# A change to a kernel

A Trainium2 kernel in Tile for eight cores. Each change is traced through the code before it is run; then its result is given, and at the end why.

## The inputs

The reference program's inputs, by name, type and shape, before any split over the cores:

~~~text
L0_attn_in_features: bfloat16 [2, 2048, 256]
L0_attn_q_proj_weight: bfloat16 [256, 256]
L0_attn_k_proj_weight: bfloat16 [256, 256]
L0_attn_v_proj_weight: bfloat16 [256, 256]
L0_attn_o_proj_weight: bfloat16 [256, 256]
L0_ffn_router_DE: bfloat16 [256, 8]
L0_ffn_w_in_shared_FD: bfloat16 [512, 256]
L0_ffn_w_out_shared_DF: bfloat16 [256, 512]
L0_ffn_w_swiglu_FD: bfloat16 [512, 256]
L0_ffn_w_in_eDF: bfloat16 [8, 256, 512]
L0_ffn_w_swiglu_eDF: bfloat16 [8, 256, 512]
L0_ffn_w_out_eFD: bfloat16 [8, 512, 256]
L1_attn_W: bfloat16 [512, 256]
L1_ffn_W1: bfloat16 [1024, 256]
L1_ffn_b1: bfloat16 [1024]
L1_ffn_W2: bfloat16 [256, 1024]
L1_ffn_b2: bfloat16 [256]
~~~

## The kernel

This version passes the check below.

~~~python
import concourse.bass as bass
import concourse.tile as tile
from concourse import mybir
from concourse.masks import make_identity
BF = mybir.dt.bfloat16
F32 = mybir.dt.float32
F16 = mybir.dt.float16
AF = mybir.ActivationFunctionType
OP = mybir.AluOpType
AX = mybir.AxisListType
GROUPS = [list(range(8))]
NEG = -1e30
EPS = 1e-5
SLACK = 200.0
CAP = 64
SAFE = 72.0
NB = 4
def input_shard_spec():
    return {
        "L0_attn_in_features": ("core_a", None, None),
        "L0_attn_q_proj_weight": (("core_b", "hbm"), None),
        "L0_attn_k_proj_weight": (("core_b", "hbm"), None),
        "L0_attn_v_proj_weight": (("core_b", "hbm"), None),
    }
class K:
    def __init__(self, tc, ins, outs, slow=False):
        self.tc, self.nc, self.ins, self.out = tc, tc.nc, ins, outs[0]
        self.slow = slow
        self.cap = 128 if slow else CAP
        self.dq = tc.nc.scalar if slow else tc.nc.sync
    def wt(self, shape, dtype=F32):
        return self.pw.tile(shape, dtype, name="w", tag="w")
    def setup(self):
        nc, tc, ins = self.nc, self.tc, self.ins
        cp = self.cp
        xf = ins["L0_attn_in_features"][:, :, :].rearrange("b s d -> (b s) d")
        self.xf = xf
        self.xall = [self.sp.tile([128, 4, 256], BF, name=f"xall{i}", tag="n2", bufs=5) for i in range(4)]
        wq = cp.tile([64, 256], BF, name="wq")
        wk = cp.tile([64, 256], BF, name="wk")
        wv = cp.tile([64, 256], BF, name="wv")
        nc.scalar.dma_start(out=wq[:], in_=ins["L0_attn_q_proj_weight"][:, :])
        nc.scalar.dma_start(out=wk[:], in_=ins["L0_attn_k_proj_weight"][:, :])
        nc.scalar.dma_start(out=wv[:], in_=ins["L0_attn_v_proj_weight"][:, :])
        for i in range(4):
            self.dq.dma_start(out=self.xall[i][:],
                              in_=xf[512 * i:512 * i + 512, :].rearrange("(n p) d -> p n d", p=128))
        self.own = (self.dq.partition_id() % 4) * 128
        self.g_pe = (nc.tensor.partition_id() // 4) * 4
        self.g_dve = (nc.vector.partition_id() // 4) * 4
        self.ident = cp.tile([128, 128], BF, name="ident")
        make_identity(nc, self.ident[:])
        self.ones = cp.tile([128, 128], BF, name="ones")
        nc.vector.memset(self.ones[:], 1.0)
        self.onesf = cp.tile([128, 128], F32, name="onesf")
        nc.vector.memset(self.onesf[:], 1.0)
        self.mhalf = cp.tile([128, 4], F32, name="mhalf")
        nc.vector.memset(self.mhalf[:], -0.5)
        self.before = cp.tile([128, 128], BF, name="before")
        nc.gpsimd.affine_select(out=self.before[:], in_=self.ones[:], compare_op=OP.is_ge, fill=0.0,
                                base=-1, pattern=[[1, 128]], channel_multiplier=-1)
        self.slot = cp.tile([128, self.cap], BF, name="slot")
        ps = self.wt([128, self.cap])
        nc.tensor.matmul(ps[:], lhsT=self.ones[:], rhs=self.before[:, 0:self.cap], start=True, stop=True)
        nc.vector.tensor_scalar(out=self.slot[:], in0=ps[:], scalar1=1.0, scalar2=None, op0=OP.add)
        self.used = cp.tile([128, 8], F32, name="used")
        nc.vector.memset(self.used[:], 0.0)
        self.selT = cp.tile([128, 4], BF, name="selT")
        nc.vector.tensor_copy(self.selT[:], self.ident[:].rearrange("p (h j) -> p h j", j=32)[:, :, 16])
        if self.slow:
            self.kone = cp.tile([128, 1], F32, name="kone")
            nc.vector.tensor_reduce(out=self.kone[:], in_=self.selT[:], axis=AX.X, op=OP.add)
            self.negq = cp.tile([128, 128], BF, name="negq")
            self.negk = cp.tile([128, 128], BF, name="negk")
            for m, a in ((self.negq, -1), (self.negk, 1)):
                nc.gpsimd.memset(m[:], 0.0)
                nc.gpsimd.affine_select(out=m[:], in_=m[:], compare_op=OP.is_ge, fill=NEG, base=0,
                                        pattern=[[a, 128]], channel_multiplier=-a)
        else:
            self.hsel = cp.tile([128, 4], BF, name="hsel")
            nc.vector.tensor_reduce(out=self.hsel[:], in_=self.ident[:].rearrange("p (h j) -> p h j", j=32),
                                    axis=AX.X, op=OP.max)
            self.smax = cp.tile([4, 4, 2], F32, name="smax")
            self.bound = cp.tile([128, 4], F32, name="bound")
            self.alpha = cp.tile([128, 4], F32, name="alpha")
        self.wqT = cp.tile([128, 2, 2, 128], BF, name="wqT")
        self.wkT = cp.tile([128, 2, 128], BF, name="wkT")
        self.wvT = cp.tile([128, 2, 64], BF, name="wvT")
        nc.vector.memset(self.wqT[:], 0.0)
        nc.vector.memset(self.wkT[:], 0.0)
        for w, dst, sc in ((wq, self.wqT, 0.25), (wk, self.wkT, 1.0), (wv, self.wvT, 1.0)):
            ps = self.wt([128, 2, 64], BF)
            for k in range(2):
                nc.tensor.transpose(ps[:, k, :], w[:, 128 * k:128 * k + 128], self.ident[:64, :64])
            if dst is self.wvT:
                nc.scalar.activation(dst[:], ps[:], AF.Copy)
            elif dst is self.wkT:
                nc.scalar.activation(
                    dst[:].rearrange("p k (h j) -> p k h j", j=32)[:, :, :, 0:16],
                    ps[:].rearrange("p k (h j) -> p k h j", j=16), AF.Copy, scale=sc)
            else:
                for v in range(2):
                    nc.scalar.activation(
                        dst[:, :, v, :].rearrange("p k (g j) -> p k g j", j=64)[:, :, :, 32 * v:32 * v + 16],
                        ps[:].rearrange("p k (g v j) -> p k g v j", v=2, j=16)[:, :, :, v, :], AF.Copy, scale=sc)
        self.qT = [cp.tile([128, 2, 512], BF, name=f"qT{i}") for i in range(4)]
        self.kT = [cp.tile([128, 512], BF, name=f"kT{i}") for i in range(4)]
        self.On = cp.tile([128, 8, 128], BF, name="On")
        nc.vector.memset(self.On[:], 0.0)
        self.va = [cp.tile([128, 4, 4, 32], BF, name=f"va{i}") for i in range(4)]
        for i in range(4):
            nc.vector.memset(self.va[i][:, :, :, 16:32], 1.0)
    def load_weights(self):
        nc, cp, ins = self.nc, self.cp, self.ins
        wo = cp.tile([128, 2, 256], BF, name="wo")
        self.dq.dma_start(out=wo[:], in_=ins["L0_attn_o_proj_weight"][:, :].rearrange("(k p) v -> p k v", p=128))
        router = cp.tile([128, 2, 8], BF, name="router")
        self.dq.dma_start(out=router[:], in_=ins["L0_ffn_router_DE"][:, :].rearrange("(k p) e -> p k e", p=128))
        self.router = router
        self.win, self.wsw, self.wout = [], [], []
        for e in range(8):
            a = cp.tile([128, 2, 512], BF, name=f"win{e}")
            b = cp.tile([128, 2, 512], BF, name=f"wsw{e}")
            c = cp.tile([128, 4, 256], BF, name=f"wout{e}")
            self.dq.dma_start(out=a[:], in_=ins["L0_ffn_w_in_eDF"][e, :, :].rearrange("(k p) f -> p k f", p=128))
            self.dq.dma_start(out=b[:], in_=ins["L0_ffn_w_swiglu_eDF"][e, :, :].rearrange("(k p) f -> p k f", p=128))
            self.dq.dma_start(out=c[:], in_=ins["L0_ffn_w_out_eFD"][e, :, :].rearrange("(k p) d -> p k d", p=128))
            self.win.append(a)
            self.wsw.append(b)
            self.wout.append(c)
        wsi = self.sp.tile([128, 4, 256], BF, name="wsi", tag="n2", bufs=5)
        wss = self.sp.tile([128, 4, 256], BF, name="wss", tag="n2", bufs=5)
        wso = self.sp.tile([128, 2, 512], BF, name="wso", tag="n2", bufs=5)
        self.dq.dma_start(out=wsi[:], in_=ins["L0_ffn_w_in_shared_FD"][:, :].rearrange("(k p) d -> p k d", p=128))
        self.dq.dma_start(out=wss[:], in_=ins["L0_ffn_w_swiglu_FD"][:, :].rearrange("(k p) d -> p k d", p=128))
        self.dq.dma_start(out=wso[:], in_=ins["L0_ffn_w_out_shared_DF"][:, :].rearrange("(k p) f -> p k f", p=128))
        self.wk1 = cp.tile([128, 2, 256], BF, name="wk1")
        wv1 = self.sp.tile([128, 2, 256], BF, name="wv1", tag="n2", bufs=5)
        W = ins["L1_attn_W"]
        self.dq.dma_start(out=self.wk1[:], in_=W[0:256, :].rearrange("(k p) d -> p k d", p=128))
        self.dq.dma_start(out=wv1[:], in_=W[256:512, :].rearrange("(k p) d -> p k d", p=128))
        w1 = self.sp.tile([128, 8, 256], BF, name="w1", tag="n4", bufs=2)
        w2 = self.sp.tile([128, 2, 1024], BF, name="w2", tag="n4", bufs=2)
        self.b1 = cp.tile([8, 128], BF, name="b1")
        self.b2 = cp.tile([1, 256], BF, name="b2")
        self.dq.dma_start(out=w1[:], in_=ins["L1_ffn_W1"][:, :].rearrange("(k p) d -> p k d", p=128))
        self.dq.dma_start(out=w2[:], in_=ins["L1_ffn_W2"][:, :].rearrange("(k p) f -> p k f", p=128))
        self.dq.dma_start(out=self.b1[:], in_=ins["L1_ffn_b1"][:].rearrange("(o f) -> o f", o=8))
        self.dq.dma_start(out=self.b2[:], in_=ins["L1_ffn_b2"][:].rearrange("(o f) -> o f", o=1))
        yield 14000.0
        wop = self.sp.tile([128, 2, 16, 32], BF, name="wop", tag="hT", bufs=1)
        nc.gpsimd.memset(wop[:], 0.0)
        for k in range(2):
            nc.gpsimd.tensor_copy(wop[:, k, :, 0:16], wo[:, k, :].rearrange("p (h j) -> p h j", j=16))
        self.woT = cp.tile([128, 4, 256], BF, name="woT")
        yield self.v("pool", 2000)
        ps = self.wt([128, 4, 256], BF)
        for g in range(4):
            for k in range(2):
                nc.tensor.transpose(ps[:, g, 128 * k:128 * k + 128],
                                    wop[:, k, 4 * g:4 * g + 4, :].rearrange("p h j -> p (h j)"), self.ident[:])
        nc.vector.tensor_copy(self.woT[:], ps[:])
        self.events["wo"] = self.v("dve", 662, self.pe(8 * 66))
        yield 26000.0
        def transposed(src, nk, cols, name, thr=None):
            dst = cp.tile([128, cols // 128, nk * 128], BF, name=name)
            n = cols // 128
            per = min(n, max(1, 1024 // (nk * 128)))
            for c0 in range(0, n, per):
                ps = self.wt([128, per, nk * 128], BF)
                for c in range(c0, c0 + per):
                    for k in range(nk):
                        nc.tensor.transpose(ps[:, c - c0, 128 * k:128 * k + 128],
                                            src[:, k, 128 * c:128 * c + 128], self.ident[:])
                d = dst[:, c0:c0 + per, :]
                if thr is None:
                    nc.vector.tensor_copy(d, ps[:])
                    r = self.v("dve", 662, self.pe(8 * 66))
                else:
                    b = self.sp.tile([128, per, nk * 128], BF, name="qb", tag="qb", bufs=1)
                    nc.vector.tensor_scalar(out=b[:], in0=ps[:], scalar1=thr[:, 1:2], scalar2=None, op0=OP.is_lt)
                    nc.vector.scalar_tensor_tensor(out=d, in0=ps[:], scalar=thr[:, 0:1], in1=b[:],
                                                   op0=OP.is_gt, op1=OP.subtract)
                    r = self.v("dve", 2000, self.pe(8 * 66))
                self.wr = r
                yield r
            return dst
        self.wsiT = yield from transposed(wsi, 4, 256, "wsiT")
        self.wssT = yield from transposed(wss, 4, 256, "wssT")
        self.wsoT = yield from transposed(wso, 2, 512, "wsoT")
        self.events["shared"] = self.wr
        self.wv1T = yield from transposed(wv1, 2, 256, "wv1T")
        self.events["l1w"] = self.wr
        for nm, w in (("1", w1), ("2", w2)):
            wf = w[:].rearrange("p a b -> p (a b)")
            sa = cp.tile([128, 4], F32, name="as" + nm)
            for q in range(4):
                nc.vector.tensor_reduce(out=sa[:, q:q + 1], in_=wf[:, 512 * q:512 * q + 512], axis=AX.X, op=OP.add,
                                        apply_absolute_value=True)
                yield self.v("dve", 600)
            ps = self.wt([128, 4])
            nc.tensor.matmul(ps[:], lhsT=self.onesf[:], rhs=sa[:], start=True, stop=True)
            thr = cp.tile([128, 2], F32, name="thr" + nm)
            tot = cp.tile([128, 1], F32, name="tot" + nm)
            nc.vector.tensor_reduce(out=tot[:], in_=ps[:], axis=AX.X, op=OP.add)
            nc.vector.tensor_scalar(out=thr[:, 0:1], in0=tot[:], scalar1=0.5 / 262144.0, scalar2=0.5 * EPS,
                                    op0=OP.mult, op1=OP.add)
            nc.vector.tensor_scalar(out=thr[:, 1:2], in0=thr[:, 0:1], scalar1=-1.0, scalar2=None, op0=OP.mult)
            yield self.v("dve", 210, self.pe(60))
            if nm == "1":
                self.w1T = yield from transposed(w, 8, 256, "w1T", thr)
            else:
                self.w2T = yield from transposed(w, 2, 1024, "w2T", thr)
        self.events["ffnw"] = self.wr
    def masks(self):
        nc, cp = self.nc, self.cp
        yield 30000.0
        pidp = nc.gpsimd.partition_id()
        off = (3 - (pidp % 4)) * 128
        t1 = self.sp.tile([128, 896], BF, name="t1", tag="hT", bufs=1)
        t2 = self.sp.tile([128, 896], BF, name="t2", tag="xe", bufs=1)
        nc.gpsimd.memset(t1[:], 0.0)
        nc.gpsimd.memset(t2[:], 0.0)
        nc.gpsimd.affine_select(out=t1[:], in_=t1[:], compare_op=OP.is_ge, fill=NEG, base=384,
                                pattern=[[-1, 896]], channel_multiplier=1)
        a = t2[:].rearrange("p (r t) -> p r t", t=128)
        nc.gpsimd.affine_select(out=a, in_=a, compare_op=OP.is_ge, fill=NEG, base=384,
                                pattern=[[-128, 7], [1, 128]], channel_multiplier=-1)
        yield self.v("pool", 3000)
        self.m1 = cp.tile([128, 512], BF, name="m1")
        self.m2 = cp.tile([128, 512], BF, name="m2")
        nc.gpsimd.tensor_copy(self.m1[:], t1[:, bass.ds(off, 512)])
        nc.gpsimd.tensor_copy(self.m2[:], t2[:, bass.ds(off, 512)])
        self.events["masks"] = self.v("pool", 1200)
    def v(self, eng, dur, after=0.0):
        s = max(self.clk[eng], after)
        self.clk[eng] = s + dur
        return s + dur + {"pe": 200.0, "act": 200.0, "dve": 140.0, "pool": 200.0}[eng]
    def pe(self, dur, after=0.0, tiles="full"):
        if self.clk["pe"] < 18000:
            dur *= 1.6
        if tiles != self.tiles:
            dur += 109
            self.tiles = tiles
        return self.v("pe", dur, after)
    def sched(self, threads, until=None):
        live = self.live = self.live + [[p, g, 0.0, None] for p, g in threads]
        while live and until not in self.events:
            best = None
            now = self.clk["pe"]
            for th in live:
                if th[3] is not None:
                    if th[3] not in self.events:
                        continue
                    th[2] = max(th[2], self.events[th[3]])
                    th[3] = None
                key = (0, th[0]) if th[2] <= now else (1, th[2], th[0])
                if best is None or key < best[0]:
                    best = (key, th)
            assert best is not None, "no thread can go on"
            th = best[1]
            self.clk["pe"] = max(now, th[2])
            r = next(th[1], self)
            if r is self:
                live.remove(th)
            elif isinstance(r, str):
                th[3] = r
            else:
                th[2] = r + SLACK
    def qkv(self, i):
        nc, sp, lp = self.nc, self.sp, self.lp
        x = self.xall[i]
        st = sp.tile([128, 4, 6], F32, name="lst", bufs=2)
        mv = sp.tile([128, 4, 2], F32, name="lmv", bufs=2)
        rs = sp.tile([128, 4], F32, name="lrs", bufs=2)
        late = [None, "3", "2", "1"][i]
        if i:
            yield "start%d" % i
            both = lp.tile([128, 2, 1024], BF, name="xx", tag="xTA" + late)
            xn = both[:, 0, :].rearrange("p (t d) -> p t d", t=4)
            xnT = both[:, 1, :].rearrange("p (k t) -> p k t", k=2)
        else:
            xn = sp.tile([128, 4, 256], BF, name="lxn", tag="lxn", bufs=1)
            xnT = sp.tile([128, 2, 512], BF, name="lxnT", tag="lxnT", bufs=1)
            xn, xnT = xn[:], xnT[:]
        for t in range(4):
            nc.vector.bn_stats(st[:, t, :], x[:, t, :])
            nc.vector.bn_aggr(mv[:, t, :], st[:, t, :])
            r = self.v("dve", 410)
            if i:
                yield r
        nc.vector.tensor_scalar(out=rs[:], in0=mv[:, :, 1], scalar1=EPS, scalar2=None, op0=OP.add)
        nc.gpsimd.tensor_tensor(out=rs[:], in0=rs[:], in1=self.mhalf[:], op=OP.pow)
        r = self.v("pool", 983, self.v("dve", 70))
        yield r
        for t in range(4):
            nc.vector.tensor_scalar(out=xn[:, t, :], in0=x[:, t, :], scalar1=mv[:, t, 0:1], scalar2=rs[:, t:t + 1],
                                    op0=OP.subtract, op1=OP.mult)
            q = self.v("dve", 256, r)
        yield q
        if i == 0:
            self.events["start1"] = q
        ps = self.wt([128, 2, 512], BF)
        for t in range(4):
            for k in range(2):
                nc.tensor.transpose(ps[:, k, 128 * t:128 * t + 128], xn[:, t, 128 * k:128 * k + 128], self.ident[:])
        r = self.pe(8 * 66)
        if i == 0:
            nc.scalar.activation(xnT[:, 1, :], ps[:, 1, :], AF.Copy)
            nc.vector.tensor_copy(xnT[:, 0, :], ps[:, 0, :])
            r = max(self.v("dve", 331, r), self.v("act", 478, r))
        else:
            nc.vector.tensor_copy(xnT, ps[:])
            r = self.v("dve", 662, r)
        yield r
        sq = None
        if not self.slow:
            sq = lp.tile([128, 3, 512], BF, name="sq", tag="vA" + (late or "2"))
        def project(w, out):
            for k in range(2):
                nc.tensor.matmul(out, lhsT=w[:, k, :], rhs=xnT[:, k, :], start=k == 0, stop=k == 1)
            return self.pe(2 * 263)
        v_in = None
        for n in range(2):
            if n == 0:
                if i == 0:
                    ps = self.psS.tile([128, 2, 512], F32, name="S", tag="S")
                    v_in = ps[:, 1, 0:256].rearrange("p (t j) -> p t j", t=4)
                    src = ps[:, 0, :]
                else:
                    ps = self.wt([128, 512])
                    src = ps[:]
                r = project(self.wkT, src)
                parts = [(self.kT[i][:], src, 0, 1)]
            elif i == 0:
                ps = self.psS.tile([128, 2, 512], F32, name="S", tag="S")
                for v in range(2):
                    r = project(self.wqT[:, :, v, :], ps[:, v, :])
                parts = [(self.qT[i][:], ps[:], 1, 2)]
            else:
                parts = []
                for v in range(2):
                    ps = self.wt([128, 512])
                    r = project(self.wqT[:, :, v, :], ps[:])
                    parts.append((self.qT[i][:, v, :], ps[:], 1 + v, 1))
            for dst, src, a, m in parts:
                if i == 0 and not self.slow:
                    nc.scalar.activation(sq[:, a:a + m, :] if m > 1 else sq[:, a, :], src, AF.Square)
                    rq = self.v("act", 427 * m + 51, r)
                if self.slow and n == 0:
                    nc.vector.tensor_scalar(out=dst, in0=src, scalar1=self.kone[:], scalar2=None, op0=OP.add)
                else:
                    nc.vector.tensor_copy(dst, src)
                rr = self.v("dve", 533 * m + 66, r)
                if i and not self.slow:
                    nc.gpsimd.tensor_tensor(out=sq[:, a, :], in0=dst, in1=dst, op=OP.mult)
                    rq = self.v("pool", 1107, rr)
                yield self.clk["pe"]
        r = rr
        if i < 3 and i:
            self.events["start%d" % (i + 1)] = r
        elif i == 0:
            self.events["start2"] = r
        if v_in is None:
            ps = self.wt([128, 4, 64])
            v_in = ps[:]
        for t in range(4):
            for k in range(2):
                nc.tensor.matmul(v_in[:, t, :], lhsT=xnT[:, k, 128 * t:128 * t + 128], rhs=self.wvT[:, k, :],
                                 start=k == 0, stop=k == 1)
        nc.vector.tensor_copy(self.va[i][:, :, :, 0:16], v_in.rearrange("p t (h j) -> p t h j", j=16))
        self.events["qkv%d" % i] = self.v("dve", 330, self.pe(8 * 30))
        if not self.slow:
            yield rq
            r = yield from self.score_bound(i, sq, rq)
        self.events["qk%d" % i] = r
        yield self.clk["pe"]
    def score_bound(self, i, sq, r):
        nc, sp = self.nc, self.sp
        bank = self.pa.tile([128, 512], F32, name="bank", tag="acc")
        ps = bank[:, 0:32].rearrange("p (w t h) -> p w t h", w=2, t=4)
        for t in range(4):
            ts = slice(128 * t, 128 * t + 128)
            nc.tensor.matmul(ps[:, 0, t, :], lhsT=sq[:, 0, ts], rhs=self.hsel[:], start=True, stop=True)
            for v in range(2):
                nc.tensor.matmul(ps[:, 1, t, :], lhsT=sq[:, 1 + v, ts], rhs=self.hsel[:], start=v == 0, stop=v == 1)
        z = sp.tile([128, 2, 4], BF, name="z", tag="z", bufs=2)
        nc.vector.tensor_reduce(out=z[:], in_=ps.rearrange("p w t h -> p w h t"), axis=AX.X, op=OP.max)
        r = self.v("dve", 95, self.pe(12 * 66, r))
        yield r
        ps = bank[0:4, 32:288].rearrange("p (w t) -> p w t", w=2)
        for w in range(2):
            nc.tensor.matmul(ps[:, w, :], lhsT=z[:, w, :], rhs=self.ident[:], start=True, stop=True)
        m = self.smax[:, i, :]
        nc.vector.tensor_reduce(out=m, in_=ps, axis=AX.X, op=OP.max)
        if i:
            nc.vector.tensor_tensor(out=m[:, 0:1], in0=m[:, 0:1], in1=self.smax[:, i - 1, 0:1], op=OP.max)
        dg = sp.tile([4, 4], BF, name="dg", tag="dg", bufs=2)
        nc.vector.tensor_scalar(out=dg[:], in0=self.ident[0:4, 0:4], scalar1=m[:, 0:1], scalar2=m[:, 1:2],
                                op0=OP.mult, op1=OP.mult)
        r = self.v("dve", 450, self.pe(132))
        yield r
        ps = bank[:, 288:292]
        nc.tensor.matmul(ps, lhsT=self.ones[0:4, :], rhs=dg[:], start=True, stop=True)
        b = self.bound[:, i:i + 1]
        nc.vector.tensor_reduce(out=b, in_=ps, axis=AX.X, op=OP.max)
        nc.vector.tensor_scalar(out=b, in0=b, scalar1=1.0 / (SAFE * SAFE), scalar2=1.0, op0=OP.mult, op1=OP.max)
        nc.vector.reciprocal(self.alpha[:, i:i + 1], b)
        return self.v("dve", 210, self.pe(30))
    def row_max(self, c):
        nc, sp = self.nc, self.sp
        for t in range(4):
            ts = slice(128 * t, 128 * t + 128)
            mx = sp.tile([128, 4, 4], F32, name="rmx", tag="rmx", bufs=2)
            for h in range(4):
                rows = slice(64 * (h // 2), 64 * (h // 2) + 64)
                for kb in range(c + 1):
                    n = 512 if kb < c else 128 * t + 128
                    S = self.psS.tile([128, 2, 512], F32, name="S", tag="S")
                    nc.tensor.matmul(S[:, 0, 0:n], lhsT=self.qT[c][rows, h % 2, ts], rhs=self.kT[kb][rows, 0:n],
                                     start=True, stop=kb < c)
                    if kb == c:
                        nc.tensor.matmul(S[:, 0, ts], lhsT=self.ident[:], rhs=self.negq[:], start=False, stop=True)
                    nc.vector.tensor_reduce(out=mx[:, h, kb:kb + 1], in_=S[:, 0, 0:n], axis=AX.X, op=OP.max)
                    self.v("dve", 600, self.pe(300))
            nm = sp.tile([128, 4], F32, name="rnm", tag="rnm", bufs=2)
            nc.vector.tensor_reduce(out=nm[:], in_=mx[:, :, 0:c + 1], axis=AX.X, op=OP.max)
            low = sp.tile([128, 2, 128], BF, name="low", tag="low", bufs=1)
            nc.vector.memset(low[:], 0.0)
            for v in range(2):
                nc.vector.tensor_scalar(
                    out=low[:, v, :].rearrange("p (g j) -> p g j", j=64)[:, :, 32 * v + 16:32 * v + 17],
                    in0=nm[:].rearrange("p (g v) -> p g v", v=2)[:, :, v:v + 1], scalar1=-1.0, scalar2=None,
                    op0=OP.mult)
            ps = self.wt([128, 2, 128])
            for v in range(2):
                nc.tensor.matmul(ps[:, v, :], lhsT=low[:, v, :], rhs=self.ident[:], start=True, stop=True)
            nc.vector.tensor_tensor(out=self.qT[c][:, :, ts], in0=self.qT[c][:, :, ts], in1=ps[:], op=OP.add)
            self.v("dve", 1000, self.pe(300))
    def attention(self):
        nc, sp = self.nc, self.sp
        pend = []
        sfree = [0.0, 0.0]
        ofree = 0.0
        def av(item):
            c, kt, P, lo, O, te = item
            for i in range(4):
                h = 2 * (i % 2) + i // 2
                nc.tensor.matmul(O[32 * h:32 * h + 32, lo:], lhsT=self.va[kt // 4][:, kt % 4, h, :],
                                 rhs=P[:, i, lo:], start=kt == 0, stop=kt == 4 * c + 3)
            return self.pe((512 - lo) / 1.95, te, "v")
        for c in range(NB):
            if self.slow:
                yield "qkv%d" % c
                self.row_max(c)
            O = self.po.tile([128, 512], F32, name="O", tag="O")
            for kt in range(4 * c + 4):
                if kt == 0:
                    yield "qk%d" % c
                if kt == 4 * c:
                    yield "qkv%d" % c
                lo = max(0, kt * 128 - c * 512)
                kb, ko = kt // 4, (kt % 4) * 128
                P = sp.tile([128, 4, 512], BF, name="P", bufs=2 if self.slow else 3)
                for pair in range(2):
                    yield max(sfree[0], self.clk["pe"])
                    S = self.psS.tile([128, 2, 512], F32, name="S", tag="S")
                    for j in range(2):
                        nc.tensor.matmul(S[:, j, lo:], lhsT=self.kT[kb][64 * j:64 * j + 64, ko:ko + 128],
                                         rhs=self.qT[c][64 * j:64 * j + 64, pair, lo:], start=True,
                                         stop=not (self.slow and kt >= 4 * c))
                        if self.slow and kt >= 4 * c:
                            nc.tensor.matmul(S[:, j, lo:lo + 128], lhsT=self.ident[:], rhs=self.negk[:],
                                             start=False, stop=True)
                    r = self.pe((512 - lo) / 1.95, 0.0, "qk")
                    nc.scalar.activation(P[:, 2 * pair:2 * pair + 2, lo:], S[:, :, lo:], AF.Exp,
                                         scale=1.0 if self.slow else self.alpha[:, c:c + 1])
                    r = self.v("act", (512 - lo) * 2 / 1.2 + 55, r)
                    sfree = [sfree[1], r]
                    if pair == 0 and len(pend) > (0 if self.slow else 1):
                        av(pend.pop(0))
                if kt >= 4 * c:
                    nc.gpsimd.affine_select(out=P[:, :, lo:lo + 128], in_=P[:, :, lo:lo + 128], compare_op=OP.is_ge,
                                            fill=0.0, base=0, pattern=[[0, 4], [1, 128]], channel_multiplier=-1)
                    r = self.v("pool", 550, r)
                pend.append((c, kt, P, lo, O, r))
            while pend:
                yield max(pend[0][-1], ofree)
                r = av(pend.pop(0))
            Os = sp.tile([128, 512], BF, name="Os", tag="Os", bufs=1)
            nc.vector.tensor_copy(Os[:], O[:])
            ofree = self.v("dve", 600, r)
            self.Os[c] = Os
            self.events["O%d" % c] = ofree
        self.late = True
    def normalise(self, c):
        nc, tc, sp = self.nc, self.tc, self.sp
        yield "O%d" % c
        Os = self.Os[c]
        ps = self.wt([128, 4, 4])
        for t in range(4):
            nc.tensor.matmul(ps[:, t, :], lhsT=Os[:, 128 * t:128 * t + 128], rhs=self.selT[:], start=True, stop=True)
        rec = sp.tile([128, 4, 4], F32, name="rec", tag="rec", bufs=1)
        nc.vector.reciprocal(rec[:], ps[:])
        rex = sp.tile([128, 4, 4, 32], BF, name="rex", tag="rex", bufs=1)
        nc.vector.tensor_copy(rex[:], rec[:].unsqueeze(3).to_broadcast([128, 4, 4, 32]))
        yield self.v("dve", 350, self.v("dve", 170, self.pe(4 * 60)))
        ps = self.wt([128, 512])
        for t in range(4):
            nc.tensor.matmul(ps[:, 128 * t:128 * t + 128], lhsT=rex[:, t, :, :].rearrange("p h j -> p (h j)"),
                             rhs=self.ident[:], start=True, stop=True)
        On = self.On
        nc.vector.tensor_tensor(out=On[:, bass.ds(self.g_dve, 4), :], in0=Os[:].rearrange("p (r t) -> p r t", r=4),
                                in1=ps[:].rearrange("p (r t) -> p r t", r=4), op=OP.mult)
        r = self.v("dve", 600, self.pe(4 * 70))
        ev = sp.tile([128, 8, 128], BF, name="ev", tag="ev", bufs=2)
        with tc.collective(replica_groups=GROUPS, shared_outs=[ev[:]], sems=1) as cc:
            (rs,) = cc.sems
            n = cc.remote_dma_broadcast_einops(ev[:], On[:], remote_sem=rs, rearrange="R p S f -> S p R f")
            cc.wait_inc(rs, n, acquire=[ev[:]])
        self.ev[c] = ev
        self.events["ev%d" % c] = r + 5500
    def layernorm(self, x, T, nm, after):
        nc, sp = self.nc, self.sp
        st = sp.tile([T, 6], F32, name="st" + nm, tag="st", bufs=4)
        mv = sp.tile([T, 2], F32, name="mv" + nm, tag="mv", bufs=4)
        yield after
        nc.vector.bn_stats(st[:], x)
        nc.vector.bn_aggr(mv[:], st[:])
        rs = sp.tile([T, 1], F32, name="rs" + nm, tag="rs", bufs=4)
        nc.vector.tensor_scalar(out=rs[:], in0=mv[:, 1:2], scalar1=EPS, scalar2=None, op0=OP.add)
        nc.gpsimd.tensor_tensor(out=rs[:], in0=rs[:], in1=self.mhalf[:T, 0:1], op=OP.pow)
        xn = sp.tile([T, 256], BF, name="xn" + nm, tag="xn" + nm, bufs=2)
        r = self.v("pool", 505, self.v("dve", 650, after))
        yield r
        nc.vector.tensor_scalar(out=xn[:], in0=x, scalar1=mv[:, 0:1], scalar2=rs[:], op0=OP.subtract, op1=OP.mult)
        return xn, self.v("dve", 323, r)
    def transposeT(self, xn, T, nm):
        nc, sp = self.nc, self.sp
        ps = self.wt([128, 2, T], BF)
        for k in range(2):
            nc.tensor.transpose(ps[:, k, :], xn[:, 128 * k:128 * k + 128], self.ident[:T, :T])
        xT = sp.tile([128, 2, T], BF, name="xT" + nm, tag="xT" + nm, bufs=2)
        nc.vector.tensor_copy(xT[:], ps[:])
        return xT, self.v("dve", 198, self.pe(140))
    def chunk(self, c):
        nc, tc, sp = self.nc, self.tc, self.sp
        T = 128
        if c >= 2:
            yield "x2_%d" % (c - 2)
        if c == 3:
            yield "l1w"
        if c < 2:
            yield "wo"
        xr = sp.tile([T, 256], BF, name="xr", tag="xr", bufs=2)
        self.dq.dma_start(out=xr[:], in_=self.xf[bass.ds(self.own + 512 * c, 128), :])
        yield "ev%d" % c
        ev = self.ev[c]
        ps = self.wt([T, 256])
        for g in range(4):
            nc.tensor.matmul(ps[:], lhsT=ev[:, bass.ds(self.g_pe + g, 1), :].rearrange("p a t -> p (a t)"),
                             rhs=self.woT[:, g, :], start=g == 0, stop=g == 3)
        x1 = sp.tile([T, 256], F32, name="x1", tag="x1", bufs=2)
        nc.vector.tensor_tensor(out=x1[:], in0=ps[:], in1=xr[:], op=OP.add)
        xn, r = yield from self.layernorm(x1[:], T, "a", self.v("dve", 335, self.pe(4 * 131)))
        yield r
        xT, r = self.transposeT(xn, T, "a")
        yield r
        ps = self.wt([T, 8])
        for k in range(2):
            nc.tensor.matmul(ps[:], lhsT=xT[:, k, :], rhs=self.router[:, k, :], start=k == 0, stop=k == 1)
        sc = sp.tile([T, 8], F32, name="sc", tag="sc", bufs=2)
        th = sp.tile([T, 8], F32, name="th", tag="th", bufs=2)
        top = sp.tile([T, 8], F32, name="top", tag="top", bufs=2)
        nc.vector.tensor_copy(sc[:], ps[:])
        nc.scalar.activation(th[:], sc[:], AF.Tanh, scale=0.5)
        nc.vector.max(out=top[:], in_=sc[:])
        nc.vector.tensor_scalar(out=th[:], in0=th[:], scalar1=0.5, scalar2=0.5, op0=OP.mult, op1=OP.add)
        gt = sp.tile([T, 8], BF, name="gt", tag="gt", bufs=2)
        nc.vector.scalar_tensor_tensor(out=gt[:], in0=sc[:], scalar=top[:, 1:2], in1=th[:], op0=OP.is_ge, op1=OP.mult)
        sel = sp.tile([T, 8], BF, name="sel", tag="sel", bufs=2)
        nc.vector.tensor_scalar(out=sel[:], in0=sc[:], scalar1=top[:, 1:2], scalar2=None, op0=OP.is_ge)
        r = self.v("dve", 450, self.v("act", 100, self.v("dve", 73, self.pe(60))))
        yield r
        ps = self.wt([T, 8])
        nc.tensor.matmul(ps[:], lhsT=self.before[:], rhs=sel[:], start=True, stop=True)
        pos = sp.tile([T, 8], BF, name="pos", tag="pos", bufs=2)
        nc.vector.scalar_tensor_tensor(out=pos[:], in0=ps[:], scalar=1.0, in1=sel[:], op0=OP.add, op1=OP.mult)
        nc.vector.tensor_tensor(out=self.used[:], in0=self.used[:], in1=pos[:], op=OP.max)
        if c == 3 and not self.slow:
            bad = sp.tile([128, 3], F32, name="bad", tag="bad", bufs=1)
            nc.vector.tensor_reduce(out=bad[:, 0:1], in_=self.bound[:], axis=AX.X, op=OP.max)
            nc.vector.tensor_reduce(out=bad[:, 1:2], in_=self.used[:], axis=AX.X, op=OP.max)
            nc.vector.tensor_scalar(out=bad[:, 0:1], in0=bad[:, 0:1], scalar1=1.0, scalar2=None, op0=OP.is_gt)
            nc.vector.scalar_tensor_tensor(out=bad[:, 2:3], in0=bad[:, 1:2], scalar=CAP + 0.5, in1=bad[:, 0:1],
                                           op0=OP.is_gt, op1=OP.max)
        r = self.v("dve", 140, self.pe(30))
        yield "shared"
        cap, own = self.cap, c < 3 or self.slow
        yield "masks"
        if own:
            yield "acc%d" % c
        O1 = sp.tile([T, 8, cap], BF, name="O1", tag="O1" if own else "n2", bufs=1 if own else 5)
        nc.vector.tensor_tensor(out=O1[:], in0=self.slot[:].unsqueeze(1).to_broadcast([T, 8, cap]),
                                in1=pos[:].unsqueeze(2).to_broadcast([T, 8, cap]), op=OP.is_equal)
        D = sp.tile([T, 8, cap], BF, name="D", tag="D" if own else "n2", bufs=1 if own else 5)
        nc.vector.tensor_tensor(out=D[:], in0=O1[:], in1=gt[:].unsqueeze(2).to_broadcast([T, 8, cap]), op=OP.mult)
        rD = self.v("dve", 1000, r)
        xe = sp.tile([128, 2, 8, cap], BF, name="xe", tag="xe" if own else "n2", bufs=1 if own else 5)
        if own:
            acc = self.pa.tile([T, 256], F32, name="acc", tag="acc")
        else:
            acc = self.po.tile([T, 256], F32, name="acc", tag="O")
        pend = []
        free = [0.0, 0.0]
        def flush():
            te, fn = pend.pop(0)
            return fn(te)
        def unit(es, f0, nf, n):
            ne = len(es)
            size = ne * nf * n
            if size <= 256:
                U = self.wt([128, 2, ne, nf, n])
            else:
                U = self.psS.tile([128, 2, ne, nf, n], F32, name="U", tag="S")
            for s in range(2):
                for i, ex in enumerate(es):
                    for f in range(nf):
                        for k in range(2):
                            nc.tensor.matmul(U[:, s, i, f, :],
                                             lhsT=ex[1 + s][:, k, 128 * (f0 + f):128 * (f0 + f) + 128],
                                             rhs=ex[0][:, k, :], start=k == 0, stop=k == 1)
            r = self.pe(4 * ne * nf * (n / 1.95 + 1))
            th = sp.tile([128, ne, nf, n], F16, name="uth", tag="uth", bufs=2)
            nc.scalar.activation(th[:], U[:, 0, :, :, :], AF.Tanh, scale=0.5)
            u = sp.tile([128, ne, nf, n], BF, name="uu", tag="uu", bufs=2)
            nc.vector.scalar_tensor_tensor(out=u[:], in0=th[:], scalar=1.0, in1=U[:, 0, :, :, :],
                                           op0=OP.add, op1=OP.mult)
            hh = sp.tile([128, ne, nf, n], BF, name="uh", tag="uh", bufs=5)
            nc.vector.tensor_tensor(out=hh[:], in0=u[:], in1=U[:, 1, :, :, :], op=OP.mult)
            r = self.v("act", size / 1.2 + 51, r)
            r = self.v("dve", 2 * (size * 1.04 + 66), r)
            t = max(free[0], self.clk["pe"])
            free[0], free[1] = free[1], r
            return hh, r
        def shared(f0, nf):
            hh, r = unit([(xT[:], self.wsiT[:], self.wssT[:])], f0, nf, T)
            def out(te):
                for f in range(nf):
                    nc.tensor.matmul(acc[:], lhsT=hh[:, 0, f, :], rhs=self.wsoT[:, f0 + f, :],
                                     start=f0 + f == 0, stop=False)
                return self.pe(nf * 133 + 60, te)
            pend.append((r, out))
        def pair(p):
            es = [(xe[:, :, e, :], self.win[e][:], self.wsw[e][:]) for e in (2 * p, 2 * p + 1)]
            if self.late:
                hh, r = unit(es, 0, 4, cap)
                hs = [hh[:, 0, :, :], hh[:, 1, :, :]]
            else:
                h0, r = unit(es[0:1], 0, 4, cap)
                yield max(free[0], self.clk["pe"])
                h1, r = unit(es[1:2], 0, 4, cap)
                hs = [h0[:, 0, :, :], h1[:, 0, :, :]]
            def out(te):
                y = self.wt([128, 256])
                for f in range(4):
                    for i in range(2):
                        nc.tensor.matmul(y[64 * i:64 * i + 64, :], lhsT=hs[i][:, f, :],
                                         rhs=self.wout[2 * p + i][:, f, :], start=f == 0, stop=f == 3)
                te = self.pe(4 * 131, te, "half")
                ys = sp.tile([128, 256], BF, name="ys", tag="ys", bufs=2)
                if self.late:
                    nc.scalar.activation(ys[:], y[:], AF.Copy)
                    te = self.v("act", 264, te)
                else:
                    nc.vector.tensor_copy(ys[:], y[:])
                    te = self.v("dve", 335, te)
                def combine(te):
                    nc.tensor.matmul(acc[:], lhsT=OT[:, p, :], rhs=ys[:], start=False, stop=p == 3)
                    return self.pe(131 + 60, te)
                pend.append((te, combine))
                return te
            pend.append((r, out))
        def alone(e):
            hh, r = unit([(xe[:, :, e, :], self.win[e][:], self.wsw[e][:])], 0, 4, cap)
            def out(te):
                y = self.wt([128, 256])
                for f in range(4):
                    nc.tensor.matmul(y[:], lhsT=hh[:, 0, f, :], rhs=self.wout[e][:, f, :], start=f == 0, stop=f == 3)
                ys = sp.tile([128, 256], BF, name="ys", tag="ys", bufs=2)
                nc.vector.tensor_copy(ys[:], y[:])
                te = self.v("dve", 335, self.pe(4 * 131, te))
                nc.tensor.matmul(acc[:], lhsT=OT[:, e, :], rhs=ys[:], start=False, stop=e == 7)
                return self.pe(131 + 60, te)
            pend.append((r, out))
        if self.late and not self.slow:
            shared(0, 4)
            yield max(free[0], self.clk["pe"])
        else:
            for f0 in (0, 2):
                shared(f0, 2)
                yield max(free[0], self.clk["pe"])
        yield rD
        for k in range(2):
            for s0 in range(0, 8 * cap, 512):
                ps = self.wt([128, 512])
                nc.tensor.matmul(ps[:], lhsT=xn[:, 128 * k:128 * k + 128],
                                 rhs=D[:].rearrange("p e t -> p (e t)")[:, s0:s0 + 512], start=True, stop=True)
                d = xe[:, k, :, :].rearrange("p e t -> p (e t)")[:, s0:s0 + 512]
                if self.late and k == 0:
                    nc.scalar.activation(d, ps[:], AF.Copy)
                    r = self.v("act", 480, self.pe(263))
                else:
                    nc.vector.tensor_copy(d, ps[:])
                    r = self.v("dve", 598, self.pe(263))
            yield self.clk["pe"]
        ng = cap // 16
        ps = self.wt([128, ng, T], BF)
        for p in range(ng):
            nc.tensor.transpose(ps[:, p, :], O1[:].rearrange("p e t -> p (e t)")[:, 128 * p:128 * p + 128],
                                self.ident[:])
        OT = sp.tile([128, ng, T], BF, name="OT", tag="OT" if own else "n2", bufs=1 if own else 5)
        nc.vector.tensor_copy(OT[:], ps[:])
        self.v("dve", 331, self.pe(4 * 66))
        yield r
        if self.slow:
            for e in range(8):
                alone(e)
                if e:
                    flush()
                yield self.clk["pe"]
        for p in range(0 if self.slow else 4):
            yield from pair(p)
            yield max(free[0], self.clk["pe"])
            while len(pend) > (2 if self.late else 1) and p < 3:
                te = pend[0][0]
                if te > self.clk["pe"] + 300:
                    break
                flush()
                yield self.clk["pe"]
        while pend:
            yield pend[0][0]
            r = flush()
        x2 = sp.tile([T, 256], F32, name="x2", tag="x2", bufs=2)
        nc.vector.scalar_tensor_tensor(out=x2[:], in0=acc[:], scalar=0.5, in1=x1[:], op0=OP.mult, op1=OP.add)
        r = self.v("dve", 335, r)
        self.events["x2_%d" % c] = self.events["acc%d" % (c + 1)] = r
        yield "l1w"
        xn, r = yield from self.layernorm(x2[:], T, "b", r)
        yield r
        xT, r = self.transposeT(xn, T, "b")
        x2n = sp.tile([T, 256], F32, name="x2n", tag="x2n", bufs=2)
        nc.gpsimd.tensor_tensor(out=x2n[:], in0=x2[:], in1=xn[:], op=OP.add)
        self.v("pool", 620)
        yield r
        ps = self.wt([T, 256])
        for k in range(2):
            nc.tensor.matmul(ps[:], lhsT=xT[:, k, :], rhs=self.wv1T[:, k, :], start=k == 0, stop=k == 1)
        vv = sp.tile([T, 264], BF, name="vv", tag="vv", bufs=2)
        nc.vector.memset(vv[:, 256:264], 1.0)
        if c == 3 and not self.slow:
            nc.vector.tensor_copy(vv[:, 257:258], bad[:, 2:3])
        nc.vector.tensor_copy(vv[:, 0:256], ps[:])
        r = self.v("dve", 380, self.pe(270))
        vA = self.lp.tile([T, 8, 264], BF, name=f"vA{c}", tag=f"vA{c}")
        xTA = self.lp.tile([128, 8, 2, T], BF, name=f"xTA{c}", tag=f"xTA{c}")
        with tc.collective(replica_groups=GROUPS, shared_outs=[vA[:], xTA[:]], sems=2) as cc:
            r1, r2 = cc.sems
            n1 = cc.remote_dma_broadcast_einops(xTA[:].rearrange("p r k t -> p r (k t)"), xT[:].rearrange("p k t -> p (k t)"), remote_sem=r1, repeat="R p f -> S p R f")
            n2 = cc.remote_dma_broadcast_einops(vA[:], vv[:], remote_sem=r2, repeat="R p f -> S p R f")
            cc.wait_inc(r1, n1, acquire=[xTA[:]])
            cc.wait_inc(r2, n2, acquire=[vA[:]])
        self.vA[c], self.xTA[c] = vA, xTA
        rg = r + 6500
        yield self.clk["pe"]
        ps = self.wt([128, 2, T])
        for m in range(2):
            for k in range(2):
                nc.tensor.matmul(ps[:, m, :], lhsT=self.wk1[:, k, 128 * m:128 * m + 128], rhs=xT[:, k, :],
                                 start=k == 0, stop=k == 1)
        qp = sp.tile([128, 2, T], BF, name="qp", tag="qp", bufs=2)
        nc.vector.tensor_copy(qp[:], ps[:])
        r = self.v("dve", 335, self.pe(4 * 55))
        yield "masks"
        yield r
        mx = sp.tile([T, 8], F32, name="mx", tag="mx", bufs=2)
        for c2 in range(c + 1):
            if c2 == c:
                yield rg
            ps = self.wt([T, 512])
            for k in range(2):
                nc.tensor.matmul(ps[:], lhsT=qp[:, k, :], rhs=self.xTA[c2][:, bass.ds(self.g_pe, 4), k, :],
                                 start=k == 0, stop=k == 1 and c2 != c)
            if c2 == c:
                nc.tensor.matmul(ps[:], lhsT=self.ident[:], rhs=self.m1[:], start=False, stop=True)
            nc.vector.tensor_reduce(out=mx[:, c2:c2 + 1], in_=ps[:], axis=AX.X, op=OP.max)
            r = self.v("dve", 600, self.pe((3 if c2 == c else 2) * 263))
            yield self.clk["pe"]
        if c == 3 and not self.slow:
            fl = sp.tile([128, 1], BF, name="fl", tag="fl", bufs=1)
            nc.vector.tensor_reduce(out=fl[:], in_=vA[:, :, 257:258].rearrange("p r a -> p (r a)"), axis=AX.X, op=OP.max)
            ps = self.wt([128, 1])
            nc.tensor.matmul(ps[:], lhsT=self.ones[:], rhs=fl[:], start=True, stop=True)
            nc.vector.tensor_copy(self.flag[:], ps[:])
        nm = sp.tile([T, 1], F32, name="nm", tag="nm", bufs=2)
        if c:
            nc.vector.tensor_reduce(out=nm[:], in_=mx[:, 0:c + 1], axis=AX.X, op=OP.max)
        else:
            nm = mx
        dm = sp.tile([T, T], BF, name="dm", tag="dm", bufs=2)
        nc.vector.tensor_scalar(out=dm[:], in0=self.ident[:], scalar1=nm[:, 0:1], scalar2=-1.0, op0=OP.mult, op1=OP.mult)
        yield self.v("dve", 260, r)
        if c:
            yield "A%d" % (c - 1)
        if c > 1:
            yield "F%d" % (c - 2)
        yield "qkv3"
        PT2 = [sp.tile([T, 2, 4, T], BF, name="PT0", tag="lxn", bufs=1)]
        if c >= 2:
            PT2.append(sp.tile([T, 2, 4, T], BF, name="PT1", tag="lxnT", bufs=1))
        for c2 in range(c + 1):
            ps = self.wt([T, 4, T])
            nc.tensor.matmul(ps[:], lhsT=self.ones[:], rhs=dm[:].unsqueeze(1).to_broadcast([T, 4, T]),
                             start=True, stop=False)
            if c2 == c:
                nc.tensor.matmul(ps[:].rearrange("p r t -> p (r t)"), lhsT=self.ident[:], rhs=self.m2[:],
                                 start=False, stop=False)
            for r_ in range(4):
                for k in range(2):
                    nc.tensor.matmul(ps[:, r_, :],
                                     lhsT=self.xTA[c2][:, bass.ds(self.g_pe + r_, 1), k, :].rearrange("p a t -> p (a t)"),
                                     rhs=qp[:, k, :], start=False, stop=k == 1 and r_ == 3)
            nc.scalar.activation(PT2[c2 // 2][:, c2 % 2, :, :], ps[:], AF.Exp)
            r = self.v("act", 480, self.pe(8 * 66 + 263 + (263 if c2 == c else 0)))
            yield self.clk["pe"]
        yield r
        A = self.wt([T, 264])
        for c2 in range(c + 1):
            for r_ in range(4):
                nc.tensor.matmul(A[:], lhsT=PT2[c2 // 2][:, c2 % 2, r_, :],
                                 rhs=self.vA[c2][:, bass.ds(self.g_pe + r_, 1), :].rearrange("p a d -> p (a d)"),
                                 start=c2 == 0 and r_ == 0, stop=c2 == c and r_ == 3)
        rec = sp.tile([T, 1], F32, name="rc2", tag="rc2", bufs=2)
        nc.vector.reciprocal(rec[:], A[:, 256:257])
        x3 = sp.tile([T, 256], F32, name="x3", tag="x3", bufs=2)
        nc.vector.scalar_tensor_tensor(out=x3[:], in0=A[:, 0:256], scalar=rec[:], in1=x2n[:], op0=OP.mult, op1=OP.add)
        r = self.v("dve", 500, self.pe((c + 1) * 4 * 135))
        self.events["A%d" % c] = self.clk["pe"]
        xn, r = yield from self.layernorm(x3[:], T, "c", r)
        yield "ffnw"
        yield r
        xT, r = self.transposeT(xn, T, "c")
        yield r
        if c:
            yield "F%d" % (c - 1)
        nf = 512 // T
        hT = sp.tile([128, 8, T], BF, name="hT", tag="hT", bufs=1)
        for f0 in range(0, 8, nf):
            ps = self.wt([128, nf, T])
            nc.tensor.matmul(ps[:], lhsT=self.b1[:], rhs=self.ident[0:8, f0:f0 + nf].unsqueeze(2).to_broadcast([8, nf, T]), start=True, stop=False)
            for f in range(nf):
                fs = slice(128 * (f0 + f), 128 * (f0 + f) + 128)
                for k in range(2):
                    nc.tensor.matmul(ps[:, f, :], lhsT=self.w1T[:, k, fs], rhs=xT[:, k, :], start=False,
                                     stop=k == 1 and f == nf - 1)
            nc.vector.tensor_scalar(out=hT[:, f0:f0 + nf, :], in0=ps[:], scalar1=0.0, scalar2=None, op0=OP.max)
            r = self.v("dve", 598, self.pe(372 + nf * 2 * 66))
            yield self.clk["pe"]
        yield r
        F = self.wt([T, 256])
        nc.tensor.matmul(F[:], lhsT=self.ones[0:1, 0:T], rhs=self.b2[:], start=True, stop=False)
        for f in range(8):
            nc.tensor.matmul(F[:], lhsT=hT[:, f, :], rhs=self.w2T[:, f, :], start=False, stop=f == 7)
        fin = sp.tile([T, 256], BF, name="fin", tag="fin", bufs=2)
        nc.vector.tensor_tensor(out=fin[:], in0=F[:], in1=x3[:], op=OP.add)
        self.v("dve", 335, self.pe(263 + 8 * 131))
        self.events["F%d" % c] = self.clk["pe"]
        oa = sp.tile([T, 8, 256], BF, name="oa", tag="n4", bufs=2)
        with tc.collective(replica_groups=GROUPS, shared_outs=[oa[:]], sems=1) as cc:
            (r1,) = cc.sems
            n1 = cc.remote_dma_broadcast_einops(oa[:], fin[:], remote_sem=r1, repeat="R p f -> S p R f")
            cc.wait_inc(r1, n1, acquire=[oa[:]])
        for b in range(2):
            self.dq.dma_start(out=self.out[b, 512 * c:512 * c + 512, :].rearrange("(r t) d -> t r d", t=128),
                              in_=oa[:, 4 * b:4 * b + 4, :])
        yield self.clk["pe"]
    def emit(self):
        tc = self.tc
        self.ev, self.vA, self.xTA, self.Os = {}, {}, {}, {}
        self.clk = {"pe": 0.0, "act": 0.0, "dve": 0.0, "pool": 0.0}
        self.events = {"acc0": 0.0}
        self.late = False
        self.live = []
        self.tiles = "full"
        with tc.sbuf_pool(name="const", bufs=1) as self.cp, tc.sbuf_pool(name="work", bufs=1) as self.sp, \
                tc.sbuf_pool(name="l1", bufs=1) as self.lp, \
                tc.psum_pool(name="ps", bufs=2) as self.psS, tc.psum_pool(name="po", bufs=1) as self.po, \
                tc.psum_pool(name="pa", bufs=1) as self.pa, tc.psum_pool(name="pw", bufs=2) as self.pw:
            self.setup()
            self.sched([(0.1 * i, self.qkv(i)) for i in range(4)] + [(2, self.attention()),
                        (2.5, self.load_weights()), (2.6, self.masks())]
                       + [(1, self.normalise(c)) for c in range(NB)]
                       + [(3 + 0.1 * c, self.chunk(c)) for c in range(NB)])
def kernel(tc: tile.TileContext, ins: dict, outs: list) -> None:
    nc = tc.nc
    with tc.sbuf_pool(name="flag", bufs=1) as fp:
        flag = fp.tile([128, 1], mybir.dt.int32, name="flag")
        fast = K(tc, ins, outs)
        fast.flag = flag
        fast.emit()
        redo = nc.values_load(flag[0:1, 0:1], min_val=0, max_val=128)
        with tc.If(redo, preferred_fallthrough_block=False):
            K(tc, ins, outs, slow=True).emit()
~~~

## The check

Each version is built for the chip and then run in the instruction-level simulator with its race detector on. The run must end, and the outputs must be finite and agree with the reference within bounds. A version can fail by a data race, a semaphore race, a deadlock, NaN or inf, wrong values, a read of memory that it has not written, or a refusal by the build. The simulator fills memory that was never written with NaN and refuses most reads of bytes that still belong to an earlier tile. Tile gives a tile its slot at its first write; tiles of one tag take their slots in the order in which the code first writes them, while other ready work may be reordered; a deadlock over slots is found when the kernel is built.

## Change 1, to the kernel above

~~~diff
--- before.py
+++ after.py
@@ -1,3 +1,4 @@
+from contextlib import nullcontext
 import concourse.bass as bass
 import concourse.tile as tile
 from concourse import mybir
@@ -897,10 +898,13 @@
                 tc.psum_pool(name="ps", bufs=2) as self.psS, tc.psum_pool(name="po", bufs=1) as self.po, \
                 tc.psum_pool(name="pa", bufs=1) as self.pa, tc.psum_pool(name="pw", bufs=2) as self.pw:
             self.setup()
-            self.sched([(0.1 * i, self.qkv(i)) for i in range(4)] + [(2, self.attention()),
-                        (2.5, self.load_weights()), (2.6, self.masks())]
-                       + [(1, self.normalise(c)) for c in range(NB)]
-                       + [(3 + 0.1 * c, self.chunk(c)) for c in range(NB)])
+            with tc.manual_schedule(engines={mybir.EngineType.PE, mybir.EngineType.DVE, mybir.EngineType.Activation, mybir.EngineType.Pool}) if not self.slow else nullcontext():
+                self.sched([(0.1 * i, self.qkv(i)) for i in range(4)] + [(2, self.attention()),
+                            (2.5, self.load_weights()), (2.6, self.masks())]
+                           + [(1, self.normalise(c)) for c in range(NB)]
+                           + [(3 + 0.1 * c, self.chunk(c)) for c in range(NB)], until="qk1")
+            with nullcontext():
+                self.sched([])
 def kernel(tc: tile.TileContext, ins: dict, outs: list) -> None:
     nc = tc.nc
     with tc.sbuf_pool(name="flag", bufs=1) as fp:
~~~

### Trace

1. Hunks in order.
 - Import: `nullcontext` comes in; no buffer.
 - `emit`: the one `self.sched(...)` call moves under `tc.manual_schedule(engines={PE, DVE, Activation, Pool})` for the fast build only, and stops at `until="qk1"`.
 - A second call, `self.sched([])` under `nullcontext()`, carries on. Slots, tags, shapes and semaphores keep their definitions; what alters is the freedom to reorder on four engines.

2. Does the split lose or repeat a thread? `live = self.live = self.live + [...]` binds one list, and `live.remove(th)` edits that same list. The second call starts from the surviving entries with their times and awaited events. `until=None` is never an event name, so it runs until `live` is empty. Generators resume where they stopped. The slow build makes the same split with no manual order. The only `with` inside a thread body is `tc.collective`, and no `yield` lies inside one. This closes.

3. The new risk: with four engines held to code order, a tile's first write may stand ahead of the last read of the tile whose slot it needs. That could be a cycle at build. Only tiles held across a `yield` can do this. Up to "qk1" these are `bank` (tag "acc", 1 slot), `O` (1), `P` (3), `S` (2), `sq`, and the "lst/lmv/lrs" tiles (2 each).

4. `bank`: can `score_bound(1)` open while `score_bound(0)` is between its yields? The clock is run by hand. `qkv(0)` yields 3033, 4197, about 6120, then projects at 6320 and 7361. It opens `bank` at about 10550, takes its second part at 12452 and its third at 13722, and sets `qk0`=14320. At that time `qkv(1)` has only done its statistics; its normalising comes near 15049. The first bank is therefore fully emitted first.

5. `score_bound(2)` against `score_bound(1)`: `qkv(1)` projects at about 18470, 19302 and 19937. Its Pool squares end near 21179, 22836 and 23943, giving `rq`≈24143, so its bank opens near 24343. Two yields follow, near 25.6k and 27.6k, and `qk1` is set after the second, near 27.8k. `qkv(2)` transposes near 21.4k and projects from about 23.5k; three Pool squares of 1107 queue behind 23943 and the attention selects, so its `rq` lies near 29.5k. The margin is about 2 microseconds of model clock, and the first phase stops at `qk1`. No overlap is found.

6. `S`: `qkv(0)` uses both slots, and `v_in` lives in the first. Its value matmuls and copy are emitted at about 9245, before attention's first `S` at 14520. Later each `S` gets its `Exp` in the same section, so the third `S` needs only an earlier activation.

7. `P`: for kt=0 and kt=1 `pend` reaches 2. At kt=2, after the first `Exp`, `av(pend.pop(0))` reads P0. P3, the fourth tile, is written at kt=3, after that `av` in code order. At kt=3 P1 is popped. `O` for c=1 is first written by an `av` after `tensor_copy(Os[:], O[:])`. This holds.

8. `sq`: tags "vA2" (i=0), "vA3", "vA2" (i=2). sq2's first Pool write, near 23.5k, follows `score_bound(0)`'s reading matmuls at 10550. Statistics tiles: `qkv(2)` starts at 10517, after `qkv(0)`'s last use at 3233.

9. Tag "w", 2 slots: in `qkv`, `load_weights` and `normalise` each `wt` tile is filled and read out before the next `yield`, so interleaving never holds one open. Tag "n2", 5 slots: `wss`, `wso`, `wv1` wait for xall0, xall1, xall2 on the sync queue, which is outside the set. Those reads are DVE work, emitted near 3233, 15049 and 18996, ahead of the first shared transposes past 26200.

10. Could fixed order drop a dependency? Nothing removes a semaphore; Tile still draws them from accesses, and the Trainium skill's PSUM page asks for guarding by bank, which same-tensor and slot tracking still supply. Whether `manual_schedule` has further conditions is not in the printed lines.

11. Weighing: no operand, tile or access is new. The riskiest place is the single-slot `bank` across `score_bound` yields under fixed PE order; it closes because generation 0 ends near 13.8k, before generation 1 opens near 24.3k, and generation 2 opens after `qk1`. The forecast is a pass, with a slot deadlock at build as the remaining risk.

Verdict before the run: it passes the check (chance of passing: 77 in 100).

### Result

The version passed the check.

## Why change 1 passed

A near version deadlocked:

~~~text
concourse.bass_interp.DeadlockException: Deadlock detected!
Tile vv_6713 (needed by I-6714, InstMemset from kernel.py::760) is waiting for a slot of tag 'vv' (without tag= or offset=, a tile's tag is its name) of pool 'work' (bufs=2); all of that tag's slots are held by vv_5594, vv_6159.
Tile wso_3438 (needed by I-3441, InstDMACopy from kernel.py::136) is waiting for a slot of tag 'n2' of pool 'work' (bufs=5); all of that tag's slots are held by wsi_3436, wss_3437, xall1_3270, xall2_3271, xall3_3272.
[cut]
~~~

From that version to this one:

~~~diff
--- before.py
+++ after.py
@@ -1,2 +1,3 @@
+from contextlib import nullcontext
 import concourse.bass as bass
 import concourse.tile as tile
@@ -898,10 +899,11 @@
                 tc.psum_pool(name="pa", bufs=1) as self.pa, tc.psum_pool(name="pw", bufs=2) as self.pw:
             self.setup()
-            with tc.manual_schedule(engines={mybir.EngineType.PE, mybir.EngineType.DVE, mybir.EngineType.Activation, mybir.EngineType.Pool}):
+            with tc.manual_schedule(engines={mybir.EngineType.PE, mybir.EngineType.DVE, mybir.EngineType.Activation, mybir.EngineType.Pool}) if not self.slow else nullcontext():
                 self.sched([(0.1 * i, self.qkv(i)) for i in range(4)] + [(2, self.attention()),
                             (2.5, self.load_weights()), (2.6, self.masks())]
                            + [(1, self.normalise(c)) for c in range(NB)]
                            + [(3 + 0.1 * c, self.chunk(c)) for c in range(NB)], until="qk1")
-            self.sched([])
+            with nullcontext():
+                self.sched([])
 def kernel(tc: tile.TileContext, ins: dict, outs: list) -> None:
     nc = tc.nc
~~~

The easiest break is an Activation order that puts a slot-waiting load ahead of the work that frees the slot. The slow build has exactly that: `self.dq = tc.nc.scalar if slow else tc.nc.sync`. `load_weights` emits every load before its first `yield`, while `qkv(0)` awaits its Pool result.

The `n2` tag has five slots: four `xall` tiles and `wsi` fill them, `wss` takes the slot of `xall0`, and `wso` needs that of `xall1`. In manual order the `wso` load on the scalar queue stands before the Activation copy `nc.scalar.activation(xnT[:, 1, :], ps[:, 1, :], AF.Copy)`. `xall1` is released only after the DVE normalisation of `qkv(1)`, which in code order stands behind `qkv(0)`'s DVE write of `kT[0]`, and the matmuls before that write read that `xnT`: a cycle.

The near message shows it: `wso_3438`, for an `InstDMACopy`, waits on `n2` held by `wsi`, `wss` and `xall1` to `xall3`. The `vv` wait is likely downstream.

The deciding line is `if not self.slow else nullcontext()`. It alters only the slow build, so the cycle lay there. In the fast build these loads go through sync, outside the manual set. The rule comes from code and message; no skill page is needed. The slow arm's order on a chip was not run.

The trace in hindsight. The forecast was right; the result is decided by step 2, "no manual order" in the slow build, with step 9's "on the sync queue, which is outside the set". The two were never joined: that the slow build's `dq` is scalar went unmentioned, so the danger removed was not named.

Step 9 is false in "each `wt` tile is filled and read out before the next `yield`". For i>0, n=1, both query tiles are filled, then `yield self.clk["pe"]` falls between their copies, so the second is held across it. Step 3's "these are" list omits that tile and `xall`, and also `xn`, `xnT`, `z`, `dg` and `wop`, which are held across a `yield` too. The pass shows that none of them closes a cycle here.

Steps 4 and 5 rest on model-clock times; the pass settles their doubt about `bank`, and step 10's about conditions of `manual_schedule`.

To carry over. When engines are put under manual order, check for each build variant which engine issues its loads, and whether a load waiting for a slot stands ahead on that engine of work needed to free the slot.
